# Moving the K-stack build from direct PSUM-to-stack engine copies to staged evacuation with a DRAM scratch round trip

A Trainium2 kernel in raw Bass, reviewed for correctness before it was run.

## The reference

~~~python
import numpy as np
import jax
import jax.numpy as jnp
def _softmax(x, axis=-1):
    return jax.nn.softmax(x, axis=axis)
def _gelu(x):
    return jax.nn.gelu(x, approximate=True)
def _silu(x):
    return jax.nn.silu(x)
def _sigmoid(x):
    return jax.nn.sigmoid(x)
def _layernorm(x, axis=-1, eps=1e-05):
    m = jnp.mean(x, axis=axis, keepdims=True)
    v = jnp.var(x, axis=axis, keepdims=True)
    return (x - m) / jnp.sqrt(v + eps)
def _scatter_add(tgt, idx, src, axis=0):
    return tgt.at[idx].add(src)
def _segment_sum(src, seg, n):
    return jax.ops.segment_sum(src, seg, n)
kernel_name = 'mk_xattn_seq_d1_seqx_r4_954da3'
def setup_inputs(seed: int=0):
    np.random.seed(seed)
    _w = jnp.asarray
    def _rec_inputs():
        import jax
        import jax.numpy as jnp
        _rk = jax.random.key(seed)
        x = -0.0003929 + 0.9999 * jax.random.normal(jax.random.fold_in(_rk, 1), (16, 112, 1024), jnp.float32)
        _lenS = 112 - jax.random.randint(jax.random.fold_in(_rk, 7), (16,), 0, max(1, 112 // 4) + 1, jnp.int32)
        _lenS2 = 375 - jax.random.randint(jax.random.fold_in(_rk, 8), (16,), 0, max(1, 375 // 4) + 1, jnp.int32)
        _ctx_4096P = jax.random.normal(jax.random.fold_in(_rk, 11), (16, 16, 1024), jnp.float32)
        _ctx_4096c = jax.random.dirichlet(jax.random.fold_in(_rk, 511), 0.3 * jnp.ones((16,), jnp.float32), (16, 375))
        _ctx_4096t = jnp.einsum('bsk,bkd->bsd', _ctx_4096c, _ctx_4096P)
        _ctx_4096t = _ctx_4096t * jax.lax.rsqrt(jnp.mean(jnp.square(_ctx_4096t)) + 1e-12) * 0.953939
        ctx_4096 = 2.81802e-05 + 1.00001 * (_ctx_4096t + 0.3 * jax.random.normal(jax.random.fold_in(_rk, 611), (16, 375, 1024), jnp.float32))
        return (x, ctx_4096)
    x, ctx_4096 = _rec_inputs()
    def _L0_xattn_setup():
        import jax, jax.numpy as jnp
        import numpy as np
        H = 1024
        NH = 32
        NKV = 8
        HD = H // NH
        R = 16
        SCALING = 32.0 / 16.0
        def _lora_linear(x, W, A, B):
            return x @ W + SCALING * (x @ A @ B)
        key = jax.random.key(seed)
        ks = jax.random.split(key, 16)
        d = {'hidden_states': jax.random.normal(ks[0], (4, 256, H), jnp.float32), 'traces': jax.random.normal(ks[1], (4, 256, H), jnp.float32), 'Wq': jax.random.normal(ks[2], (H, H), jnp.float32) * 0.02, 'Aq': jax.random.normal(ks[3], (H, R), jnp.float32) * 0.02, 'Bq': jax.random.normal(ks[4], (R, H), jnp.float32) * 0.02, 'Wk': jax.random.normal(ks[5], (H, NKV * HD), jnp.float32) * 0.02, 'Ak': jax.random.normal(ks[6], (H, R), jnp.float32) * 0.02, 'Bk': jax.random.normal(ks[7], (R, NKV * HD), jnp.float32) * 0.02, 'Wv': jax.random.normal(ks[8], (H, NKV * HD), jnp.float32) * 0.02, 'Av': jax.random.normal(ks[9], (H, R), jnp.float32) * 0.02, 'Bv': jax.random.normal(ks[10], (R, NKV * HD), jnp.float32) * 0.02, 'Wo': jax.random.normal(ks[11], (H, H), jnp.float32) * 0.02, 'Ao': jax.random.normal(ks[12], (H, R), jnp.float32) * 0.02, 'Bo': jax.random.normal(ks[13], (R, H), jnp.float32) * 0.02}
        return d
    _L0_xattn_all = _L0_xattn_setup()
    _L0_xattn_in = {k: v for k, v in _L0_xattn_all.items() if k in ('Wq', 'Aq', 'Bq', 'Wk', 'Ak', 'Bk', 'Wv', 'Av', 'Bv', 'Wo', 'Ao', 'Bo')}
    del _L0_xattn_all
    return {'x': x, 'ctx_4096': ctx_4096, 'L0_xattn_Wq': _L0_xattn_in['Wq'], 'L0_xattn_Aq': _L0_xattn_in['Aq'], 'L0_xattn_Bq': _L0_xattn_in['Bq'], 'L0_xattn_Wk': _L0_xattn_in['Wk'], 'L0_xattn_Ak': _L0_xattn_in['Ak'], 'L0_xattn_Bk': _L0_xattn_in['Bk'], 'L0_xattn_Wv': _L0_xattn_in['Wv'], 'L0_xattn_Av': _L0_xattn_in['Av'], 'L0_xattn_Bv': _L0_xattn_in['Bv'], 'L0_xattn_Wo': _L0_xattn_in['Wo'], 'L0_xattn_Ao': _L0_xattn_in['Ao'], 'L0_xattn_Bo': _L0_xattn_in['Bo']}
def reference(x, ctx_4096, L0_xattn_Wq, L0_xattn_Aq, L0_xattn_Bq, L0_xattn_Wk, L0_xattn_Ak, L0_xattn_Bk, L0_xattn_Wv, L0_xattn_Av, L0_xattn_Bv, L0_xattn_Wo, L0_xattn_Ao, L0_xattn_Bo):
    import jax
    import jax.numpy as jnp
    def _L0_xattn_ref(hidden_states, traces, Wq, Aq, Bq, Wk, Ak, Bk, Wv, Av, Bv, Wo, Ao, Bo):
        import jax, jax.numpy as jnp
        import numpy as np
        H = 1024
        NH = 32
        NKV = 8
        HD = H // NH
        R = 16
        SCALING = 32.0 / 16.0
        def _lora_linear(x, W, A, B):
            return x @ W + SCALING * (x @ A @ B)
        bsz, q_len, _ = hidden_states.shape
        t_len = traces.shape[1]
        groups = NH // NKV
        q = _lora_linear(hidden_states, Wq, Aq, Bq).reshape(bsz, q_len, NH, HD)
        q = jnp.transpose(q, (0, 2, 1, 3))
        k = _lora_linear(traces, Wk, Ak, Bk).reshape(bsz, t_len, NKV, HD)
        v = _lora_linear(traces, Wv, Av, Bv).reshape(bsz, t_len, NKV, HD)
        k = jnp.transpose(k, (0, 2, 1, 3))
        v = jnp.transpose(v, (0, 2, 1, 3))
        k = jnp.repeat(k, groups, axis=1)
        v = jnp.repeat(v, groups, axis=1)
        scores = jnp.einsum('bhqd,bhtd->bhqt', q, k) / jnp.sqrt(jnp.asarray(HD, q.dtype))
        attn = jax.nn.softmax(scores, axis=-1)
        context = jnp.einsum('bhqt,bhtd->bhqd', attn, v)
        context = jnp.transpose(context, (0, 2, 1, 3)).reshape(bsz, q_len, H)
        out = _lora_linear(context, Wo, Ao, Bo)
        return hidden_states + out
    x = _L0_xattn_ref(x, ctx_4096, L0_xattn_Wq, L0_xattn_Aq, L0_xattn_Bq, L0_xattn_Wk, L0_xattn_Ak, L0_xattn_Bk, L0_xattn_Wv, L0_xattn_Av, L0_xattn_Bv, L0_xattn_Wo, L0_xattn_Ao, L0_xattn_Bo)
    return x
_drawn_inputs = setup_inputs
def setup_inputs(seed=0):
    import zlib
    import numpy as np
    out = dict(_drawn_inputs(seed))
    spreads = {}
    factors = {'L0_xattn_Aq': 8.0, 'L0_xattn_Bq': 8.0, 'L0_xattn_Ak': 8.0, 'L0_xattn_Bk': 8.0}
    for name, (base, spread) in spreads.items():
        noise = np.random.default_rng([zlib.crc32(name.encode()), seed]).standard_normal(out[name].shape)
        drawn = base * np.exp(spread * noise) if base else spread * noise
        out[name] = jnp.asarray(drawn.astype(out[name].dtype))
    for name, factor in factors.items():
        out[name] = (out[name] * factor).astype(out[name].dtype)
    return out
~~~

## The kernel before

This version passed the check below.

Parts that the change does not touch are left out, as marked.

~~~python
from contextlib import ExitStack
import concourse.bass as bass
from concourse import mybir
ALU = mybir.AluOpType
ACT = mybir.ActivationFunctionType
AX = mybir.AxisListType
F32 = mybir.dt.float32
F32R = mybir.dt.float32r
B, NQ, H = 16, 112, 1024
NT = 375
NH, NKV, HD = 32, 8, 32
R = 16
LORA = 32.0 / 16.0
P = 128
KC = H // P
HALVES = 2
JH = NKV // HALVES
RH = NH // NKV
QH = RH * NQ
KVW = NKV * HD
TC = 3
TR = NT // TC
NTE = NT + 1
QG = 4
GROUPS = B // QG
QS = 4
SM = 1.0 / float(HD) ** 0.5
ROWS = B * NQ
OT = ROWS // P
BANK = 512
WBLK = H
assert TR * TC == NT and QH <= BANK and OT * P == ROWS and GROUPS * QG == B
STK = 3 * HD
NS = TC * JH
NN = JH * RH
STM = STK + 1
NAT = 0
STB = 2
TURN = 3
VA, VB = 4, 5
CTX = 6
DEN = 7
S_IN_DEN = (3, 5, 7, 9, 11)
FOLD = 2
FOLD_O = 4
DENSE = 4
OUT = (6, 4)
PLAN = sorted(
# ... lines 49 to 55 left out
COST = {"S": QH, "P": 4 * QH, "D": 4 * QH, "N": NTE, "M": 2 * NQ, "V": 3 * KVW, "T": 2 * NT, "K": 2.7 * NTE,
        "W": 2 * BANK, "O": 6 * BANK, "Z": 3 * BANK}
LAG = 3
OLAG = 4
# ... lines 60 to 91 left out
def score_bank(i):
    return DEN if i in S_IN_DEN else STB
def at_least(eng, sem, n):
    if not isinstance(n, int) or n > 0:
        eng.wait_ge(sem, n)
def xattn_kernel(nc, x, ctxt, Wq, Aq, Bq, Wk, Ak, Bk, Wv, Av, Bv, Wo, Ao, Bo, out):
    stack = ExitStack()
    with stack:
# ... lines 100 to 139 left out
        inv_rows, at = place("inv_rows", [NH, NQ], F32, at)
        attn = [None, None]
        for h in range(HALVES):
            attn[h], at = place(f"attn{h}", [P, RH, NQ], F32, at)
        assert at <= r_kv
        wk_hi, at = place("wk_hi", [P, KC, KVW], F32R, r_kv)
        wk_lo, at = place("wk_lo", [P, KC, KVW], F32R, at)
# ... lines 147 to 149 left out
        xt_lo, at = place("xt_lo", [P, KC, QG * NQ], F32R, at)
        ct_hi, at = place("ct_hi", [P, KC, NTE], F32R, r_ct)
        ct_lo, at = place("ct_lo", [P, KC, NTE], F32R, r_ct + KC * QG * NQ * 4)
        ctx_in, at = place("ctx_in", [TR, TC, H], F32, r_cin)
        wo_hi, at = place("wo_hi", [P, KC, H], F32R, r_kv)
        wo_lo, at = place("wo_lo", [P, KC, H], F32R, r_ct)
        assert at <= r_ks
        kst, v_sb = [None, None], [None, None]
        at = r_ks
        for par in range(2):
            kst[par], at = place(f"k_stack{par}", [P, NKV, NTE], F32R, at)
        at = r_v
        for par in range(2):
            v_sb[par], at = place(f"v{par}", [TR, TC, KVW], F32, at)
        x_in, at = place("x_in", [NQ, QG, H], F32, r_x)
        qev_hi, at = place("q_out_hi", [P, QG, RH, NQ], F32R, at)
        qev_lo, at = place("q_out_lo", [P, QG, RH, NQ], F32R, at)
        def staging(tag, at):
            raw = [None, None]
            wsum = [None, None]
            for par in range(2):
                raw[par], at = place(f"w_raw{tag}{par}", [P, WBLK], F32, at)
                wsum[par], at = place(f"w_sum{tag}{par}", [P, WBLK], F32, at)
            a_st, at = place(f"a_stack{tag}", [P, KC, P], F32R, at)
            b_st, at = place(f"b_stack{tag}", [P, H], F32R, at)
            return raw, wsum, a_st, b_st, at
        raw1, wsum1, ast1, bst1, at = staging("_qkv", r_ks)
        assert at <= r_x
        raw2, wsum2, ast2, bst2, at = staging("_o", r_x)
        assert at <= top[0]
        at_raw, at_hi, at_lo, inv, res = ([None, None] for _ in range(5))
        at_raw[0], at = place("attn_rows0", [P, KC, P], F32, r_ab)
        inv[0], at = place("inv_tile0", [P, KC, P], F32, at)
        assert at <= r_w
        at_hi[0], at = place("attn_hi0", [P, KC, P], F32R, max(r_cin, r_ct + KC * H * 4))
        at_lo[0], at = place("attn_lo0", [P, KC, P], F32R, at)
        assert at <= r_ks
        at_raw[1], at = place("attn_rows1", [P, KC, P], F32, r_w)
        at_hi[1], at = place("attn_hi1", [P, KC, P], F32R, at)
        at_lo[1], at = place("attn_lo1", [P, KC, P], F32R, at)
        assert at <= r_w + NKV * QH * 4
        inv[1], at = place("inv_tile1", [P, KC, P], F32, r_ks)
        res[1], at = place("residual1", [P, H], F32, at)
        res[0], at = place("residual0", [P, H], F32, r_ks + NKV * NTE * 4)
        ps = stack.enter_context(nc.psum_tensor("ps", [P, 8, BANK], F32))
        q_scr = nc.dram_tensor("q_scratch", [2, B, HALVES, P, QH], F32, kind="Internal").ap()
        at_scr = nc.dram_tensor("attn_scratch", [P, KC, ROWS], F32, kind="Internal").ap()
        den_scr = nc.dram_tensor("den_scratch", [NH, ROWS], F32, kind="Internal").ap()
        inv_scr = nc.dram_tensor("inv_scratch", [NH, ROWS], F32, kind="Internal").ap()
        def sem(name):
            return stack.enter_context(nc.semaphore(name))
        zeroed = sem("zeroed")
        ident_set = sem("ident_set")
        ones_row = sem("ones_row")
        a_loaded = sem("a_loaded")
        b_loaded = sem("b_loaded")
        raw_in = [sem("raw_in0"), sem("raw_in1")]
        a_placed_pad = sem("a_pads")
        a_placed = sem("a_placed")
# ... lines 209 to 220 left out
        xt_lo_set = sem("xt_lo_set")
        q_done = sem("q_done")
        q_hi_set = sem("q_hi_set")
        q_lo_set = sem("q_lo_set")
        q_stored = [sem("q_stored0"), sem("q_stored1")]
        ctx_loaded = sem("ctx_loaded")
        ct_turned = sem("ct_turned")
        ct_hi_set = sem("ct_hi_set")
        ct_lo_set = sem("ct_lo_set")
        k_done = sem("k_done")
        k_hi_set = sem("k_hi_set")
        k_lo_set = sem("k_lo_set")
        v_done = sem("v_done")
        v_set = sem("v_set")
        q_in = [[sem(f"q_in{h}{par}") for par in range(2)] for h in range(HALVES)]
        nat_done = sem("nat_done")
        max_done = sem("max_done")
        m_turned = sem("m_turned")
        m_neg = sem("m_neg")
        m_in = [sem("m_in0"), sem("m_in1")]
        st_done = sem("st_done")
        exp_done = sem("exp_done")
        pv_done = sem("pv_done")
        psum_added = sem("prob_sums")
        den_done = sem("den_done")
# ... lines 246 to 271 left out
        W_ALL = [
            (Wq, Aq, Bq, H), (Wk, Ak, Bk, KVW), (Wv, Av, Bv, KVW), (Wo, Ao, Bo, H),
        ]
        W_O = 3
        FIRST_BLOCK = [0, KC, KC + 2, KC + 4, 2 * KC + 4]
        QKV_BLOCKS = FIRST_BLOCK[W_O]
        A_LOADS = [16, 32, 48, 48 + 16 * NKV]
        B_LOADS = [16 * 4 * (w + 1) for w in range(4)]
        RAW_LOADS = []
# ... lines 281 to 311 left out
        def store_den(eng, n, b, h):
            eng.wait_ge(den_copied, n + 1)
            rows = den_scr.rearrange("(j h r) n -> h j r n", j=JH, h=HALVES)
            eng.dma_start(rows[h, :, :, bass.ds(b * NQ, NQ)],
                          den_sb[0:P:HD, :].rearrange("j (r q) -> j r q", r=RH)).then_inc(den_stored, 16)
        def load_den(eng, b):
            eng.dma_start(den_rows[:, :], den_scr[:, bass.ds(b * NQ, NQ)]).then_inc(den_in, 16)
        def store_inv(eng, b):
            eng.wait_ge(inv_set, b + 1)
            eng.dma_start(inv_scr[:, bass.ds(b * NQ, NQ)], inv_rows[:, :]).then_inc(inv_stored, 16)
        def load_residual(eng, pair, par):
            if not isinstance(pair, int) or pair > 0:
                eng.wait_ge(out_stored[par], 16 * pair)
            eng.dma_start(res[par][:, :], x_rows[bass.ds((2 * pair + par) * P, P), :]).then_inc(res_in[par], 16)
        @block.sync
        def _(sp):
            def load_ab(w):
# ... lines 329 to 343 left out
                for quad in range(4):
                    sp.dma_start(b_in[32 * quad:32 * quad + R, 0:width], Bm).then_inc(b_loaded, 16)
            def load_raw(w, n):
                W = W_ALL[w][0]
# ... lines 348 to 351 left out
                if w == W_O:
                    half, r = n // RH, n % RH
                    for j in range(JH):
                        row = ((half * JH + j) * RH + r) * HD
                        sp.dma_start(raw[g % 2][j * HD:(j + 1) * HD, :], W[row:row + HD, :]).then_inc(raw_in[g % 2], 16)
                elif w == 0:
                    sp.dma_start(raw[g % 2][:, :], W[n * P:(n + 1) * P, :]).then_inc(raw_in[g % 2], 16)
# ... lines 359 to 362 left out
            def load_x(g):
                for half in range(2):
                    load_x_half(g, half)
            def load_x_half(g, half):
                cols = slice(half * H // 2, (half + 1) * H // 2)
                sp.dma_start(x_in[:, :, cols], x[bass.ds(g * QG, QG), :, cols].rearrange("b q n -> q b n")
                             ).then_inc(x_loaded[half], 16)
            def load_ctx(b):
                sp.dma_start(ctx_in[:, :, :],
# ... lines 372 to 404 left out
            with sp.Fori(1, GROUPS - 1) as g:
                next_x(g)
                for n in range(QS):
                    store_q(g, n)
            for n in range(QS):
                store_q(GROUPS - 1, n)
            def load_q(pair, off, h):
                b = 2 * pair + off
                for n, hl in enumerate((0, 1, 0)):
                    sp.dma_start(qst[off % 2][32 * n:32 * n + HD, h * JH:(h + 1) * JH, :].bitcast(F32),
                                 q_scr[hl, bass.ds(b, 1), h, :, :].rearrange("b (j d) n -> d (b j) n", d=HD)
                                 ).then_inc(q_in[h][off % 2], 16)
            sp.wait_ge(q_done, GROUPS * 2 * RH)
            load_q(0, 0, 0)
            sp.wait_ge(ct_turned, KC)
            load_ctx(1)
            load_q(0, 0, 1)
            load_q(0, 1, 0)
            load_q(0, 1, 1)
            for par in range(2):
                sp.wait_ge(q_stored[par], GROUPS * QS // 2 * 32)
            def store_attn(b, h):
                sp.wait_ge(attn_set, 2 * b + h + 1)
                sp.dma_start(at_scr[:, h * RH:(h + 1) * RH, bass.ds(b * NQ, NQ)], attn[h][:, :, :]
                             ).then_inc(attn_stored[h], 16)
            def load_inv(t, par):
                for j in range(JH):
                    sp.dma_start(inv[par][j * HD:(j + 1) * HD, :, :],
                                 inv_scr[j * KC:(j + 1) * KC, bass.ds(t * P, P)].partition_broadcast(HD)
                                 ).then_inc(inv_in[par], 16)
            def load_attn(pair, par):
                t = 2 * pair + par
                if isinstance(pair, int) and pair < 2:
                    for h in range(HALVES):
                        sp.wait_ge(attn_stored[h], 16 * 5)
                    sp.wait_ge(inv_stored, 16 * 5)
                if not isinstance(pair, int) or pair > 0:
                    sp.wait_ge(at_lo_set, t - 1)
                sp.dma_start(at_raw[par][:, :, :], at_scr[:, :, bass.ds(t * P, P)]).then_inc(at_in[par], 16)
                load_inv(t, par)
            def step(pair, off, has):
                b = 2 * pair + off
                for h in range(HALVES):
                    if "W0" in has[h]:
                        load_attn(0, 0)
                    if "W1" in has[h]:
                        sp.wait_ge(st_done, NS * 2 * (B - 1))
                        load_attn(0, 1)
                        load_residual(sp, 0, 1)
                    for kind, i, k in half_order(h, has[h]):
                        if kind == "A":
                            store_attn(b - 1 + h, 1 - h)
                        elif kind == "D":
                            store_den(sp, 2 * b + h - 1, b - 1 + h, 1 - h)
                            if "G" in has[h]:
                                load_den(sp, b - 1)
                        elif kind == "J":
                            store_inv(sp, b - 1)
                        elif kind == "K" and i == 1 and k == 0 and "C" in has[h]:
                            sp.wait_ge(ct_turned, (b + 3) * KC)
                            load_ctx(b + 3)
                        elif kind == "M":
                            sp.wait_ge(m_neg, 2 * (b + 1) + h + 1)
                            sp.dma_start(qst[(off + 1) % 2][STK:STM, h * JH:(h + 1) * JH, :].bitcast(F32)
                                         .rearrange("p j (r q) -> p (j r) q", r=RH),
                                         neg_max[:, h, :].bitcast(F32)).then_inc(m_in[h], 16)
                        elif kind == "W" and i + 1 in range(2, KC):
                            load_raw(W_O, i + 1)
                        elif kind == "Z" and (i, k) == (0, 0):
                            load_attn(1, 0)
                        elif kind == "E" and "Q" in has[h]:
                            sp.wait_ge(st_done, NS * (2 * b + h + 1))
                            load_q(pair, off + 2, h)
            def wo_factors():
                load_raw(W_O, 0)
# ... lines 480 to 482 left out
            store_attn(B - 1, 1)
            sp.wait_ge(st_done, NS * 2 * B)
            load_residual(sp, 0, 0)
            for h in range(HALVES):
                sp.wait_ge(attn_stored[h], 16 * B)
            sp.wait_ge(inv_stored, 16 * (B - 1))
# ... lines 489 to 495 left out
        def _(pool):
# ... lines 497 to 511 left out
            for par in range(2):
                pool.memset(kst[par][STK:STM, :, :].bitcast(F32), 1.0).then_inc(ones_row, 1)
                pool.wait_ge(ones_row, par + 1)
            pool.wait_ge(q_done, GROUPS * 2 * RH)
            for par, t in enumerate((ct_hi, ct_lo)):
                pool.memset(t[:, :, NT:NTE].bitcast(F32), 0.0).then_inc(ones_row, 1)
                pool.wait_ge(ones_row, par + 3)
            def step(pair, off, has):
                b = 2 * pair + off
                for h in range(HALVES):
                    n = 2 * b + h
                    for kind, i, k in half_order(h, has[h]):
                        if kind == "S" and i == 2 * JH - 1:
                            at_least(pool, den_done, n)
                            pool.wait_ge(exp_done, NS * n + 2 * JH)
                            pool.tensor_tensor(prob_sum[:, :, :], probs[:, 0, :, :], probs[:, 1, :, :], ALU.add
                                               ).then_inc(psum_added, 1)
                        elif kind == "S" and i == NS - 1:
                            pool.wait_ge(psum_added, 2 * n + 1)
                            pool.wait_ge(exp_done, NS * (n + 1))
                            pool.tensor_tensor(prob_sum[:, :, :], prob_sum[:, :, :], probs[:, 2, :, :], ALU.add
                                               ).then_inc(psum_added, 1)
# ... lines 534 to 537 left out
        def _(pe):
# ... lines 539 to 581 left out
            def q_chunk(g, c, after={}):
                if isinstance(g, int) and g == 0 and c in (4, 5):
                    pe.wait_ge(q_lo_set, c - 3)
                elif c >= 1:
                    pe.wait_ge(q_lo_set, g * 2 * RH + c - 1)
                for k in range(KC):
# ... lines 588 to 590 left out
                    if c == 2 * RH - 1:
                        if k == KC - 1:
                            mm.then_inc(q_done, 1)
                        if isinstance(g, int) and g == GROUPS - 1:
                            turn_ctx(0, k)
                        else:
                            turn_x(g + 1, k)
                    if k in after:
                        after[k]()
                if c < 2 * RH - 1:
                    mm.then_inc(q_done, 1)
            def turn_ctx(b, k):
                if k == 0:
                    pe.wait_ge(ctx_loaded, 16 * (b + 1))
                bank = ct_bank(b, k)
                if bank != TURN:
                    at_least(pe, ct_lo_set, k - 1)
                elif k == 0:
                    pe.wait_ge(k_lo_set, NKV * b)
                else:
                    pe.wait_ge(ct_lo_set, b * KC + k)
                for t in range(TC):
                    mm = pe.transpose(ps[:, bank, t * TR:(t + 1) * TR], ctx_in[:, t, k * P:(k + 1) * P],
                                      ident[0:TR, 0:TR])
                mm.then_inc(ct_turned, 1)
            def q_first(k):
                wait_lo(pe, k)
                pe.wait_ge(xt_lo_set, k + 1)
                for c in range(4):
                    mm = q_piece(0, c, k)
                    if k == KC - 1:
# ... lines 622 to 643 left out
            pe.wait_ge(q_lo_set, GROUPS * 2 * RH - 1)
            wait_qkv(pe)
            pe.wait_ge(ones_row, 4)
            def step(pair, off, has):
                b = 2 * pair + off
                cur, nxt = off % 2, (off + 1) % 2
                for h in range(HALVES):
                    n = 2 * b + h
                    m = 2 * (b + 1) + h
                    for kind, i, k in half_order(h, has[h]):
                        if kind == "V":
                            if k == 0 and i == 0:
                                at_least(pe, k_lo_set, NKV * (b + 1) + JH)
                            dst = ps[0:TR, VA + i // 2, (i % 2) * KVW:(i % 2 + 1) * KVW]
                            rows = slice(i * TR, (i + 1) * TR)
                            pe.matmul(dst, ct_hi[:, k, rows], wv_hi[:, k, :], start=(k == 0 and i != 1), stop=False,
                                      skip_group_check=True)
                            pe.matmul(dst, ct_hi[:, k, rows], wv_lo[:, k, :], start=False, stop=False,
                                      skip_group_check=True)
                            mm = pe.matmul(dst, ct_lo[:, k, rows], wv_hi[:, k, :], start=False,
                                           stop=(k == KC - 1), skip_group_check=True)
                            if k == KC - 1 and i >= 1:
                                mm.then_inc(v_done, 1)
                        elif kind == "T":
                            turn_ctx(b + 2, i)
                        elif kind == "K":
                            if k == 0:
                                at_least(pe, v_set, 2 * (b + 1) + 2)
                                if i == 1:
                                    pe.wait_ge(ct_lo_set, (b + 3) * KC)
                            if i == 0:
                                pe.wait_ge(ct_lo_set, (b + 2) * KC + k + 1)
                            cols = slice(i * P, (i + 1) * P)
                            mm = mm3(ps[:, (VA, TURN)[i], 0:NTE], wk_hi[:, k, cols], wk_lo[:, k, cols],
                                     ct_hi[:, k, :], ct_lo[:, k, :], k == 0, k == KC - 1)
                            if k == KC - 1:
                                mm.then_inc(k_done, 1)
                        elif kind == "S":
# ... lines 682 to 684 left out
                            if i == 0:
                                at_least(pe, exp_done, NS * n - 1)
                            elif i == S_IN_DEN[0]:
                                at_least(pe, den_copied, n)
                            else:
                                pe.wait_ge(exp_done, NS * n + same[-1] + 1)
                            if i == S_IN_DEN[0] and isinstance(n, int) and n == 0:
                                pe.wait_ge(a_lo, W_O + 1)
                            g, c = h * JH + i % JH, i // JH
                            pe.matmul(ps[0:TR, score_bank(i), 0:QH], kst[cur][0:STM, g, c * TR:(c + 1) * TR],
                                      qst[cur][0:STM, g, :], start=True, stop=True).then_inc(st_done, 1)
                        elif kind == "N":
                            if i == 0:
                                pe.wait_ge(q_in[h][nxt], 48 * (pair + (off + 1) // 2 + 1))
                                pe.wait_ge(k_lo_set, JH * (m + 1))
                                at_least(pe, m_neg, m)
                            at_least(pe, max_done, NN * m + i - 1)
                            g, rr = h * JH + i // RH, i % RH
                            mm = pe.matmul(ps[0:NQ, NAT + i % 2, 0:NTE], qst[nxt][0:STK, g, rr * NQ:(rr + 1) * NQ],
                                           kst[nxt][0:STK, g, :], start=True, stop=True)
                            mm.then_inc(nat_done, 1)
                        elif kind == "M":
                            pe.wait_ge(max_done, NN * (m + 1))
                            pe.transpose(ps[0:JH * RH, NAT, 0:NQ], maxima[:, h, :], ident[0:NQ, 0:NQ]
                                         ).then_inc(m_turned, 1)
                        elif kind == "P":
                            pe.wait_ge(exp_done, NS * n + JH * (i + 1))
                            if i == 0:
                                at_least(pe, attn_set, n)
                                pe.wait_ge(v_set, 2 * (b + 1))
                            for j in range(JH):
                                g = h * JH + j
                                mm = pe.matmul(ps[HD * j:HD * (j + 1), CTX, 0:QH],
                                               v_sb[cur][:, i, g * HD:(g + 1) * HD], probs[:, i, j, :],
                                               start=(i == 0), stop=(i == TC - 1))
                            mm.then_inc(pv_done, 1)
# ... lines 721 to 772 left out
        def _(act):
            def ab_hi(w, bank):
                a_st, b_st = (ast2, bst2) if w == W_O else (ast1, bst1)
                width = W_ALL[w][3]
                act.wait_ge(b_loaded, B_LOADS[w])
                at_least(act, folded, FIRST_BLOCK[w])
                act.activation(b_st[:, 0:width], b_in[:, 0:width], ACT.Copy).then_inc(b_hi, 1)
                act.wait_ge(a_turned, w + 1)
                act.activation(a_st[:, :, :].rearrange("p k n -> p (k n)"),
                               ps[:, bank:bank + 2, :].rearrange("p a n -> p (a n)"), ACT.Copy, scale=LORA
                               ).then_inc(a_hi, 1)
            def block_hi(w, n):
                g = FIRST_BLOCK[w] + n
                act.wait_ge(w_summed, g + 1)
                hi, lo = w_block(w, n)
                act.activation(hi, (wsum2 if w == W_O else wsum1)[g % 2][:, :], ACT.Copy).then_inc(w_hi, 1)
            def x_hi(g, k):
                act.wait_ge(xt_turned, g * KC + k + 1)
                act.activation(xt_hi[:, k, :], ps[:, NAT + k % 2, 0:QG * NQ], ACT.Copy).then_inc(xt_hi_set, 1)
            def q_hi(g, c):
                if c % 2 == 0:
                    at_least(act, q_stored[c // 2 % 2], 32 * (QS // 2 * g + c // 4))
                act.wait_ge(q_done, g * 2 * RH + c + 1)
                act.activation(qev_hi[:, :, c % RH, :],
                               ps[:, q_bank(g, c), 0:QG * NQ].rearrange("p (b q) -> p b q", b=QG), ACT.Copy
                               ).then_inc(q_hi_set, 1)
            def ctx_hi(b, k):
                act.wait_ge(ct_turned, b * KC + k + 1)
                act.activation(ct_hi[:, k, 0:NT], ps[:, ct_bank(b, k), 0:NT], ACT.Copy).then_inc(ct_hi_set, 1)
            def k_hi(b, par, half, j):
                act.wait_ge(k_done, 2 * b + half + 1)
                at_least(act, st_done, NS * (2 * (b - 2) + half + 1))
                for quad in range(2):
                    op = act.activation(kst[par][HD * quad:HD * (quad + 1), half * JH + j, :],
                                        ps[HD * j:HD * (j + 1), (VA, TURN)[half], 0:NTE], ACT.Copy)
                op.then_inc(k_hi_set, 1)
            ab_hi(0, FOLD)
            for k in range(KC):
                x_hi(0, k)
                block_hi(0, k)
            q_hi(0, 0)
            q_hi(0, 1)
            ab_hi(1, FOLD)
            for c in range(2, 5):
                q_hi(0, c)
            block_hi(1, 0)
            block_hi(1, 1)
            q_hi(0, 5)
# ... lines 821 to 838 left out
            def step(pair, off, has):
                b = 2 * pair + off
                cur, nxt = off % 2, (off + 1) % 2
                for h in range(HALVES):
                    n = 2 * b + h
                    m = 2 * (b + 1) + h
                    for kind, i, k in half_order(h, has[h]):
                        if kind == "V" and k == KC - 1 and i >= 1:
                            act.wait_ge(v_done, 2 * (b + 1) + i)
                            wide = 2 * KVW if i == 1 else KVW
                            c0 = 0 if i == 1 else 2
                            act.activation(v_sb[nxt][:, c0:i + 1, :].rearrange("p c n -> p (c n)"),
                                           ps[0:TR, VA + i // 2, 0:wide], ACT.Copy).then_inc(v_set, 1)
                        elif kind == "T":
                            ctx_hi(b + 2, i)
                        elif kind == "E0":
                            k_hi(b + 2, cur, 0, i)
                        elif kind == "E1":
                            k_hi(b + 1, nxt, 1, i)
                        elif kind == "S":
                            c, j = i // JH, i % JH
                            act.wait_ge(st_done, NS * n + i + 1)
                            at_least(act, pv_done, 3 * n + c - 2)
                            at_least(act, psum_added, 2 * n - (1 if c < 2 else 0))
                            act.activation(probs[:, c, j, :], ps[0:TR, score_bank(i), 0:QH], ACT.Exp, scale=SM
                                           ).then_inc(exp_done, 1)
                        elif kind == "D":
                            copy_den(n - 1)
                        elif kind == "M":
                            act.wait_ge(m_turned, m + 1)
                            at_least(act, m_in[h], 16 * (b + 1))
                            act.activation(neg_max[:, h, :], ps[0:JH * RH, NAT, 0:NQ], ACT.Copy, scale=-1.0
                                           ).then_inc(m_neg, 1)
                        elif kind == "W":
                            block_hi(W_O, i)
                            if i == OLAG - 1:
                                split(0, 0)
                        elif kind == "O" and i == 3:
                            split(0, 1)
                        elif kind == "Z" and (i, k) == (1, 0):
                            split(1, 0)
            def copy_den(n):
                act.wait_ge(den_done, n + 1)
                at_least(act, den_stored, 16 * n)
                act.activation(den_sb[:, :], ps[:, DEN, 0:QH], ACT.Copy).then_inc(den_copied, 1)
            def split(pair, par):
                t = 2 * pair + par
                act.wait_ge(at_normal, t + 1)
                at_least(act, o_done, 2 * (t - 1))
                act.activation(at_hi[par][:, :, :], at_raw[par][:, :, :], ACT.Copy).then_inc(at_hi_set, 1)
            def store_tile(pair, par):
                t = 2 * pair + par
                act.wait_ge(o_added, 2 * t + 2)
                act.dma_start(out_rows[bass.ds(t * P, P), :], res[par][:, :]).then_inc(out_stored[par], 16)
            def wo_factors():
                for par in range(2):
# ... lines 895 to 917 left out
        def _(dve):
# ... lines 919 to 926 left out
            def ab_lo(w, bank):
# ... lines 928 to 937 left out
                dve.scalar_tensor_tensor(out=st, in0=ps[rows, bank:bank + 2, :].rearrange("p a n -> p (a n)"),
                                         scalar=LORA, in1=st, op0=ALU.mult, op1=ALU.subtract).then_inc(a_lo, 1)
            def block_sum(w, n, bank):
                g = FIRST_BLOCK[w] + n
# ... lines 942 to 957 left out
            def block_lo(w, n):
# ... lines 959 to 962 left out
                hi, lo = w_block(w, n)
                dve.tensor_tensor(lo, (wsum2 if w == W_O else wsum1)[g % 2][:, :], hi, ALU.subtract
                                  ).then_inc(w_lo[0], 1)
            def x_lo(g, k):
                dve.wait_ge(xt_hi_set, g * KC + k + 1)
                dve.tensor_tensor(xt_lo[:, k, :], ps[:, NAT + k % 2, 0:QG * NQ], xt_hi[:, k, :], ALU.subtract
                                  ).then_inc(xt_lo_set, 1)
            def q_lo(g, c):
                dve.wait_ge(q_hi_set, g * 2 * RH + c + 1)
                dve.tensor_tensor(qev_lo[:, :, c % RH, :],
                                  ps[:, q_bank(g, c), 0:QG * NQ].rearrange("p (b q) -> p b q", b=QG),
                                  qev_hi[:, :, c % RH, :], ALU.subtract).then_inc(q_lo_set, 1)
            def ctx_lo(b, k):
                dve.wait_ge(ct_hi_set, b * KC + k + 1)
                dve.tensor_tensor(ct_lo[:, k, 0:NT], ps[:, ct_bank(b, k), 0:NT], ct_hi[:, k, 0:NT], ALU.subtract
                                  ).then_inc(ct_lo_set, 1)
            def k_lo(b, par, half, j):
                dve.wait_ge(k_hi_set, NKV * b + half * JH + j + 1)
                dve.tensor_tensor(kst[par][2 * HD:3 * HD, half * JH + j, :],
                                  ps[HD * j:HD * (j + 1), (VA, TURN)[half], 0:NTE],
                                  kst[par][0:HD, half * JH + j, :], ALU.subtract).then_inc(k_lo_set, 1)
            ab_place(0)
            ab_lo(0, FOLD)
            for k in range(KC):
                x_lo(0, k)
                block_sum(0, k, FOLD)
                if k:
                    block_lo(0, k - 1)
            block_lo(0, KC - 1)
            ab_place(1)
            q_lo(0, 0)
            q_lo(0, 1)
            ab_lo(1, FOLD)
# ... lines 996 to 1023 left out
            def invert(b):
                dve.wait_ge(den_in, 16 * (b + 1))
                at_least(dve, inv_stored, 16 * b)
                dve.reciprocal(inv_rows[:, :], den_rows[:, :]).then_inc(inv_set, 1)
            def copy_attn(b, n, h):
                dve.wait_ge(pv_done, TC * (n + 1))
                at_least(dve, attn_stored[h], 16 * b)
                dve.tensor_copy(attn[h][:, :, :].rearrange("p r q -> p (r q)"), ps[:, CTX, 0:QH]
                                ).then_inc(attn_set, 1)
            def step(pair, off, has):
                b = 2 * pair + off
                cur = off % 2
                for h in range(HALVES):
                    n = 2 * b + h
                    m = 2 * (b + 1) + h
                    for kind, i, k in half_order(h, has[h]):
                        if kind == "T":
                            ctx_lo(b + 2, i)
                        elif kind == "F0":
                            k_lo(b + 2, cur, 0, i)
                        elif kind == "F1":
                            k_lo(b + 1, (off + 1) % 2, 1, i)
                        elif kind == "N":
                            dve.wait_ge(nat_done, NN * m + i + 1)
                            dve.tensor_reduce(maxima[:, h, i:i + 1], ps[0:NQ, NAT + i % 2, 0:NT], AX.X,
                                              ALU.max).then_inc(max_done, 1)
                        elif kind == "I":
                            invert(b - 1)
                        elif kind == "A":
                            copy_attn(b - 1 + h, n - 1, 1 - h)
                        elif kind == "W":
                            block_sum(W_O, i, FOLD_O)
                            if i % 2 == 1:
                                block_lo(W_O, i - 1)
                            if i == OLAG - 1:
                                normalise(0, 0)
                                split(0, 0)
                        elif kind == "O" and i == 3:
                            normalise(0, 1)
                            split(0, 1)
                        elif kind == "Z" and (i, k) == (1, 0):
                            normalise(1, 0)
                            split(1, 0)
# ... lines 1067 to 1099 left out
_INS = ['x', 'ctx_4096', 'L0_xattn_Wq', 'L0_xattn_Aq', 'L0_xattn_Bq', 'L0_xattn_Wk', 'L0_xattn_Ak', 'L0_xattn_Bk',
        'L0_xattn_Wv', 'L0_xattn_Av', 'L0_xattn_Bv', 'L0_xattn_Wo', 'L0_xattn_Ao', 'L0_xattn_Bo']
_OUTS = [((B, NQ, H), 'float32')]
def kernel(**inputs):
# ... lines 1104 to 1109 left out
    for name in _INS:
        a = _np.ascontiguousarray(inputs[name])
        arrays[f"in_{name}_dram"] = a
        args.append(nc.dram_tensor(f"in_{name}_dram", a.shape, _mybir.dt.from_np(a.dtype), kind="ExternalInput").ap())
    for i, (shape, dtype) in enumerate(_OUTS):
        dt = _mybir.dt.from_np(_np.dtype(dtype))
        args.append(nc.dram_tensor(f"out_{i}_dram", shape, dt, kind="ExternalOutput").ap())
# ... lines 1117 to 1120 left out
~~~

## The change

The old code built each batch's stacked K operand (hi, hi, lo on partitions 0 to 95) with two ScalarE copies and one VectorE subtract per head. The new code evacuates a whole half of K, 128 partitions by 376 columns, with one ScalarE copy and one VectorE subtract into `kev_hi`/`kev_lo`. It stores the halves to `k_scratch` and lets the DMA queue re-lay them into `kst`, as the Q path already does. This takes most of the K instructions off ScalarE and VectorE, and it reuses SBUF that the Q phase no longer needs.

~~~diff
--- before.py
+++ after.py
@@ -163,8 +163,9 @@
             v_sb[par], at = place(f"v{par}", [TR, TC, KVW], F32, at)
         x_in, at = place("x_in", [NQ, QG, H], F32, r_x)
         qev_hi, at = place("q_out_hi", [P, QG, RH, NQ], F32R, at)
         qev_lo, at = place("q_out_lo", [P, QG, RH, NQ], F32R, at)
+        x_end = at
         def staging(tag, at):
             raw = [None, None]
             wsum = [None, None]
             for par in range(2):
@@ -175,9 +176,13 @@
             return raw, wsum, a_st, b_st, at
         raw1, wsum1, ast1, bst1, at = staging("_qkv", r_ks)
         assert at <= r_x
         raw2, wsum2, ast2, bst2, at = staging("_o", r_x)
-        assert at <= top[0]
+        kev_hi, kev_lo = [None, None], [None, None]
+        for half in range(HALVES):
+            kev_hi[half], at = place(f"k_out_hi{half}", [P, NTE], F32R, at)
+            kev_lo[half], at = place(f"k_out_lo{half}", [P, NTE], F32R, at)
+        assert at <= top[0], (at, x_end, top[0])
         at_raw, at_hi, at_lo, inv, res = ([None, None] for _ in range(5))
         at_raw[0], at = place("attn_rows0", [P, KC, P], F32, r_ab)
         inv[0], at = place("inv_tile0", [P, KC, P], F32, at)
         assert at <= r_w
@@ -192,8 +197,9 @@
         res[1], at = place("residual1", [P, H], F32, at)
         res[0], at = place("residual0", [P, H], F32, r_ks + NKV * NTE * 4)
         ps = stack.enter_context(nc.psum_tensor("ps", [P, 8, BANK], F32))
         q_scr = nc.dram_tensor("q_scratch", [2, B, HALVES, P, QH], F32, kind="Internal").ap()
+        k_scr = nc.dram_tensor("k_scratch", [2, B, HALVES, P, NTE], F32, kind="Internal").ap()
         at_scr = nc.dram_tensor("attn_scratch", [P, KC, ROWS], F32, kind="Internal").ap()
         den_scr = nc.dram_tensor("den_scratch", [NH, ROWS], F32, kind="Internal").ap()
         inv_scr = nc.dram_tensor("inv_scratch", [NH, ROWS], F32, kind="Internal").ap()
         def sem(name):
@@ -229,8 +235,10 @@
         ct_lo_set = sem("ct_lo_set")
         k_done = sem("k_done")
         k_hi_set = sem("k_hi_set")
         k_lo_set = sem("k_lo_set")
+        k_stored = [sem("k_stored0"), sem("k_stored1")]
+        k_in = [[sem(f"k_in{h}{par}") for par in range(2)] for h in range(HALVES)]
         v_done = sem("v_done")
         v_set = sem("v_set")
         q_in = [[sem(f"q_in{h}{par}") for par in range(2)] for h in range(HALVES)]
         nat_done = sem("nat_done")
@@ -413,8 +421,23 @@
                 for n, hl in enumerate((0, 1, 0)):
                     sp.dma_start(qst[off % 2][32 * n:32 * n + HD, h * JH:(h + 1) * JH, :].bitcast(F32),
                                  q_scr[hl, bass.ds(b, 1), h, :, :].rearrange("b (j d) n -> d (b j) n", d=HD)
                                  ).then_inc(q_in[h][off % 2], 16)
+            def store_k(b, half):
+                sp.wait_ge(k_lo_set, 2 * b + half + 1)
+                for hl, t in ((0, kev_hi[half]), (1, kev_lo[half])):
+                    sp.dma_start(k_scr[hl, bass.ds(b, 1), half, :, :].rearrange("b p n -> p (b n)"),
+                                 t[:, :].bitcast(F32)).then_inc(k_stored[half], 16)
+            def load_k(b, par, half):
+                sp.wait_ge(k_stored[half], 32 * (b + 1))
+                if half == 0:
+                    at_least(sp, st_done, NS * (2 * (b - 2) + 1))
+                else:
+                    at_least(sp, st_done, NS * (2 * (b - 2) + 2))
+                for n, hl in enumerate((0, 0, 1)):
+                    sp.dma_start(kst[par][HD * n:HD * (n + 1), half * JH:(half + 1) * JH, :].bitcast(F32),
+                                 k_scr[hl, bass.ds(b, 1), half, :, :].rearrange("b (j d) n -> d (b j) n", d=HD)
+                                 ).then_inc(k_in[half][par], 16)
             sp.wait_ge(q_done, GROUPS * 2 * RH)
             load_q(0, 0, 0)
             sp.wait_ge(ct_turned, KC)
             load_ctx(1)
@@ -459,8 +482,16 @@
                             if "G" in has[h]:
                                 load_den(sp, b - 1)
                         elif kind == "J":
                             store_inv(sp, b - 1)
+                        elif kind == "F0" and i == 0:
+                            store_k(b + 2, 0)
+                        elif kind == "F0" and i == JH - 1:
+                            load_k(b + 2, off % 2, 0)
+                        elif kind == "F1" and i == 0:
+                            store_k(b + 1, 1)
+                        elif kind == "F1" and i == JH - 1:
+                            load_k(b + 1, (off + 1) % 2, 1)
                         elif kind == "K" and i == 1 and k == 0 and "C" in has[h]:
                             sp.wait_ge(ct_turned, (b + 3) * KC)
                             load_ctx(b + 3)
                         elif kind == "M":
@@ -605,9 +636,9 @@
                 bank = ct_bank(b, k)
                 if bank != TURN:
                     at_least(pe, ct_lo_set, k - 1)
                 elif k == 0:
-                    pe.wait_ge(k_lo_set, NKV * b)
+                    pe.wait_ge(k_lo_set, 2 * b)
                 else:
                     pe.wait_ge(ct_lo_set, b * KC + k)
                 for t in range(TC):
                     mm = pe.transpose(ps[:, bank, t * TR:(t + 1) * TR], ctx_in[:, t, k * P:(k + 1) * P],
@@ -652,9 +683,9 @@
                     m = 2 * (b + 1) + h
                     for kind, i, k in half_order(h, has[h]):
                         if kind == "V":
                             if k == 0 and i == 0:
-                                at_least(pe, k_lo_set, NKV * (b + 1) + JH)
+                                at_least(pe, k_lo_set, 2 * (b + 1) + 1)
                             dst = ps[0:TR, VA + i // 2, (i % 2) * KVW:(i % 2 + 1) * KVW]
                             rows = slice(i * TR, (i + 1) * TR)
                             pe.matmul(dst, ct_hi[:, k, rows], wv_hi[:, k, :], start=(k == 0 and i != 1), stop=False,
                                       skip_group_check=True)
@@ -695,9 +726,9 @@
                                       qst[cur][0:STM, g, :], start=True, stop=True).then_inc(st_done, 1)
                         elif kind == "N":
                             if i == 0:
                                 pe.wait_ge(q_in[h][nxt], 48 * (pair + (off + 1) // 2 + 1))
-                                pe.wait_ge(k_lo_set, JH * (m + 1))
+                                pe.wait_ge(k_in[h][nxt], 48 * (pair + (off + 1) // 2 + 1))
                                 at_least(pe, m_neg, m)
                             at_least(pe, max_done, NN * m + i - 1)
                             g, rr = h * JH + i // RH, i % RH
                             mm = pe.matmul(ps[0:NQ, NAT + i % 2, 0:NTE], qst[nxt][0:STK, g, rr * NQ:(rr + 1) * NQ],
@@ -798,15 +829,12 @@
                                ).then_inc(q_hi_set, 1)
             def ctx_hi(b, k):
                 act.wait_ge(ct_turned, b * KC + k + 1)
                 act.activation(ct_hi[:, k, 0:NT], ps[:, ct_bank(b, k), 0:NT], ACT.Copy).then_inc(ct_hi_set, 1)
-            def k_hi(b, par, half, j):
+            def k_hi(b, half):
                 act.wait_ge(k_done, 2 * b + half + 1)
-                at_least(act, st_done, NS * (2 * (b - 2) + half + 1))
-                for quad in range(2):
-                    op = act.activation(kst[par][HD * quad:HD * (quad + 1), half * JH + j, :],
-                                        ps[HD * j:HD * (j + 1), (VA, TURN)[half], 0:NTE], ACT.Copy)
-                op.then_inc(k_hi_set, 1)
+                at_least(act, k_stored[half], 32 * b)
+                act.activation(kev_hi[half][:, :], ps[:, (VA, TURN)[half], 0:NTE], ACT.Copy).then_inc(k_hi_set, 1)
             ab_hi(0, FOLD)
             for k in range(KC):
                 x_hi(0, k)
                 block_hi(0, k)
@@ -850,12 +878,12 @@
                             act.activation(v_sb[nxt][:, c0:i + 1, :].rearrange("p c n -> p (c n)"),
                                            ps[0:TR, VA + i // 2, 0:wide], ACT.Copy).then_inc(v_set, 1)
                         elif kind == "T":
                             ctx_hi(b + 2, i)
-                        elif kind == "E0":
-                            k_hi(b + 2, cur, 0, i)
-                        elif kind == "E1":
-                            k_hi(b + 1, nxt, 1, i)
+                        elif kind == "E0" and i == 0:
+                            k_hi(b + 2, 0)
+                        elif kind == "E1" and i == 0:
+                            k_hi(b + 1, 1)
                         elif kind == "S":
                             c, j = i // JH, i % JH
                             act.wait_ge(st_done, NS * n + i + 1)
                             at_least(act, pv_done, 3 * n + c - 2)
@@ -975,13 +1003,12 @@
             def ctx_lo(b, k):
                 dve.wait_ge(ct_hi_set, b * KC + k + 1)
                 dve.tensor_tensor(ct_lo[:, k, 0:NT], ps[:, ct_bank(b, k), 0:NT], ct_hi[:, k, 0:NT], ALU.subtract
                                   ).then_inc(ct_lo_set, 1)
-            def k_lo(b, par, half, j):
-                dve.wait_ge(k_hi_set, NKV * b + half * JH + j + 1)
-                dve.tensor_tensor(kst[par][2 * HD:3 * HD, half * JH + j, :],
-                                  ps[HD * j:HD * (j + 1), (VA, TURN)[half], 0:NTE],
-                                  kst[par][0:HD, half * JH + j, :], ALU.subtract).then_inc(k_lo_set, 1)
+            def k_lo(b, half):
+                dve.wait_ge(k_hi_set, 2 * b + half + 1)
+                dve.tensor_tensor(kev_lo[half][:, :], ps[:, (VA, TURN)[half], 0:NTE], kev_hi[half][:, :],
+                                  ALU.subtract).then_inc(k_lo_set, 1)
             ab_place(0)
             ab_lo(0, FOLD)
             for k in range(KC):
                 x_lo(0, k)
@@ -1038,12 +1065,12 @@
                     m = 2 * (b + 1) + h
                     for kind, i, k in half_order(h, has[h]):
                         if kind == "T":
                             ctx_lo(b + 2, i)
-                        elif kind == "F0":
-                            k_lo(b + 2, cur, 0, i)
-                        elif kind == "F1":
-                            k_lo(b + 1, (off + 1) % 2, 1, i)
+                        elif kind == "F0" and i == 0:
+                            k_lo(b + 2, 0)
+                        elif kind == "F1" and i == 0:
+                            k_lo(b + 1, 1)
                         elif kind == "N":
                             dve.wait_ge(nat_done, NN * m + i + 1)
                             dve.tensor_reduce(maxima[:, h, i:i + 1], ps[0:NQ, NAT + i % 2, 0:NT], AX.X,
                                               ALU.max).then_inc(max_done, 1)
~~~

## The check

The check is the build for the chip, then a run in the instruction-level simulator with its race detector on. The run must end, and the outputs must be finite and agree with the reference within bounds. The ways it can end:

A. it passes
B. a data race: two accesses to the same memory (SBUF, PSUM or DRAM) that nothing orders, a PSUM bank conflict among them
C. a semaphore race: a wait that different increments can meet, or an increment or clear that is not ordered with a wait and can change what the wait sees
D. deadlock or hang: instructions wait on each other for ever, whether the build finds the cycle, the simulator stops, or the run times out
E. NaN or inf turns up in an output or on the way
F. wrong values: finite, but they differ from the reference by more than the check allows
G. a read of memory that was never written or still holds another tile's data, or an access out of bounds
H. the build refuses the kernel: no space, an operand or instruction that the hardware rules do not allow, or a check of the builder such as low-precision accumulation
I. the chip stops the program with an error

## The review, before the run

**Placement of the new buffers (least trusted).** `kev_*` starts where `staging("_o", r_x)` ends.
- That staging takes 4·4096 + 4096 + 4096 = 24576 bytes, so the four kev tiles (1504 bytes each) cover r_x+24576 to r_x+30592.
- From the same base, `x_in` takes 16384 bytes and `qev_hi` 7168, so `qev_lo` covers r_x+23552 to r_x+30720.
- All four kev tiles therefore lie inside `qev_lo`. `x_end` is recorded but appears only in the assert message.

The last Q stores must have finished reading `qev_lo` before the first K evacuation.
- Each `q_stored[par]` ends at GROUPS·QS//2·32 = 256.
- For the last group, `q_hi` waits for at most 32·(2·3+1) = 224 per parity. The stores of chunks 4–5 and 6–7 are not covered.
- The first evacuation is `k_hi(0, 0)`, in the step with b = −2. It waits for `k_done` ≥ 1, and `at_least(act, k_stored[half], 32 * b)` emits nothing at b = 0.
- `k_done` comes from TensorE, whose visible waits before the steps are `q_lo_set` ≥ 31, `wait_qkv` and `ones_row` ≥ 4. Its first K matmuls add `ct_lo_set`. None of these follows the completion of the last Q stores (chunks 4–5 and 6–7 of the last group).
- `sp.wait_ge(q_stored[par], GROUPS * QS // 2 * 32)` sits on the sync queue. The first K traffic that queue issues afterwards is `store_k`, which itself comes after `k_hi` and `k_lo`.

So ScalarE's write of `kev_hi[0]` and VectorE's write of `kev_lo[0]` appear unordered against the DMA reads of `qev_lo`. The old `k_hi` wrote `kst`, which lies elsewhere.

The possible rescue is ScalarE's `wo_factors`, whose hidden body starts `for par in range(2):` and may wait for `q_stored`. It helps only if it runs before the b = −2 step. As a function defined after `step`, it more likely runs after the prologue steps.

**Semaphore counts.**
- `k_lo_set` now counts 2 per batch, in the order (b,0), (b,1). The waits `2 * b` in `turn_ctx` and `2 * (b + 1) + 1` for V match the old 8·b and 8·(b+1)+4. A leftover old-scale wait in hidden code would hang, but none is visible.
- `k_stored[half]` rises by 32 per batch, and `load_k` waits for 32·(b+1). The next store is issued only after `k_hi` has seen the previous total.
- `k_in[h][par]` rises by 48 per load. For off = 0 the wait is 48·(pair+1) on parity 1; for off = 1 it is 48·(pair+2) on parity 0. Both match.

**kst reuse.** `load_k` waits for `st_done` ≥ NS·(2(b−2)+1) or +2. Those are the S matmuls of batch b−2 for that half, and its N matmuls precede them on TensorE. The ones row is partition 96, which the loads do not touch. Safe.

**kev reuse in steady state.** ScalarE waits for 32·b before overwriting, and VectorE follows through `k_hi_set`. Safe.

**PSUM.** VectorE reads the bank only after `k_hi_set`. TensorE returns to VA or TURN only after `k_lo_set`. No bank collision.

**Queue order.** F0's load needs S matmuls from half 0 of the same step, and F1's load needs batch b−1 complete. Half-1 N needs the F1 load from half 0. No cycle found.

**Layout and numerics.** Partition j·32+d is split by `(j d)` into d on partitions and j on the free axis. The order (0,0,1) gives hi, hi, lo against Q's hi, lo, hi, as before. Rounding to F32R still happens at the ScalarE and VectorE outputs. The padding column comes from zeroed context.

**Space.** The kev end lies below `x_end`, so the assert should hold.

Chances: A 0.25, B 0.62, C 0.02, D 0.04, E 0.01, F 0.03, G 0.01, H 0.02, I 0.00.

Forecast: B

## The result

The version failed with a data race.

~~~text
RaceCondition: Single-core race (core 0)
WRITE(k_out_hi0_97) without proper synchronization with prior op READ(q_out_lo_84) that updates q_stored0 to 256, but this WRITE only waited on q_stored0 >= 224. The prior op is SDMA packets on HWDGE queue of SP (qSPDynamicHW) engines 0,1,2,3,4,5,6,7,8,9,10,11,12,13,14,15 (#77 on engine 0).
Prior Instruction I-278 :  SP DMACopy out=[dt.float32@q_scratch_set+3268608:[[448, 128], [114688, 4], [1, 224]]] in=[dt.float32@q_out_lo_84_set:[[1792, 128], [448, 4], [1, 224]]] queue=qSPDynamicHW mode=Copy oob_is_err=True cce_op=AluOpType.bypass single_packet=False ant_dge_precooked=True  update:S[q_stored0]+=16
Current Instruction I-4817 : ACT Activation wait:S[k_done]>=1 out=[dt.float32r@k_out_hi0_97_set:[[376, 128], [1, 376]]] in=[dt.float32@ps_set+2048:[[4096, 128], [1, 376]], 0, 1, 0] func=ActivationFunctionType.Copy  update:S[k_hi_set]++1
~~~

## The repair

A later version passed the same check. Against the failing version:

~~~diff
--- before.py
+++ after.py
@@ -422,23 +422,20 @@
                     sp.dma_start(qst[off % 2][32 * n:32 * n + HD, h * JH:(h + 1) * JH, :].bitcast(F32),
                                  q_scr[hl, bass.ds(b, 1), h, :, :].rearrange("b (j d) n -> d (b j) n", d=HD)
                                  ).then_inc(q_in[h][off % 2], 16)
             def store_k(b, half):
                 sp.wait_ge(k_lo_set, 2 * b + half + 1)
                 for hl, t in ((0, kev_hi[half]), (1, kev_lo[half])):
                     sp.dma_start(k_scr[hl, bass.ds(b, 1), half, :, :].rearrange("b p n -> p (b n)"),
                                  t[:, :].bitcast(F32)).then_inc(k_stored[half], 16)
             def load_k(b, par, half):
+                at_least(sp, st_done, NS * (2 * (b - 2) + half + 1))
                 sp.wait_ge(k_stored[half], 32 * (b + 1))
-                if half == 0:
-                    at_least(sp, st_done, NS * (2 * (b - 2) + 1))
-                else:
-                    at_least(sp, st_done, NS * (2 * (b - 2) + 2))
                 for n, hl in enumerate((0, 0, 1)):
                     sp.dma_start(kst[par][HD * n:HD * (n + 1), half * JH:(half + 1) * JH, :].bitcast(F32),
                                  k_scr[hl, bass.ds(b, 1), half, :, :].rearrange("b (j d) n -> d (b j) n", d=HD)
                                  ).then_inc(k_in[half][par], 16)
             sp.wait_ge(q_done, GROUPS * 2 * RH)
             load_q(0, 0, 0)
             sp.wait_ge(ct_turned, KC)
             load_ctx(1)
             load_q(0, 0, 1)
@@ -913,21 +910,21 @@
                 t = 2 * pair + par
                 act.wait_ge(at_normal, t + 1)
                 at_least(act, o_done, 2 * (t - 1))
                 act.activation(at_hi[par][:, :, :], at_raw[par][:, :, :], ACT.Copy).then_inc(at_hi_set, 1)
             def store_tile(pair, par):
                 t = 2 * pair + par
                 act.wait_ge(o_added, 2 * t + 2)
                 act.dma_start(out_rows[bass.ds(t * P, P), :], res[par][:, :]).then_inc(out_stored[par], 16)
             def wo_factors():
-                for par in range(2):
-                    act.wait_ge(q_stored[par], GROUPS * QS // 2 * 32)
                 ab_hi(W_O, CTX)
+            for par in range(2):
+                act.wait_ge(q_stored[par], GROUPS * QS // 2 * 32)
             run_steps(act, step, wo_factors)
             copy_den(2 * B - 1)
             store_den(act, 2 * B - 1, B - 1, 1)
             split(1, 1)
             for par in range(2):
                 store_tile(0, par)
                 load_residual(act, 1, par)
             act.wait_ge(den_stored, 16 * 2 * B)
             act.wait_ge(inv_set, B - 1)
~~~

## Which parts matter

Each of these was run through the same check:

- only the part of the repair at lines 431 to 435 (from `sp.wait_ge(k_stored[half], 32 * (b + 1))`) of the failing version: failed with a data race, as before
- only the part of the repair at lines 922 to 925 (from `for par in range(2):`) of the failing version: passed the check

## Why

**Where the bytes meet.** The change places the four `kev_*` tiles right after `staging("_o", r_x)`. That staging takes four 4096-byte blocks, then 4096 bytes for `a_stack` and 4096 for `b_stack`, or 24576 bytes. From the same base, `x_in` (16384) and `qev_hi` (7168) put `qev_lo` at r_x+23552. If `place` adds no padding, `kev_hi[0]` starts 1024 bytes into `qev_lo`. It covers elements 256 to 631 of its 1792-element row, and the last of the four tiles ends at element 1759. `x_end` is recorded but nothing enforces it.

**Who still reads there.** I-278 stores from `q_out_lo` to offset 3268608 of `q_scratch`.
- One step of the first index is 16·2·128·448 = 1835008, which leaves 1433600.
- That is 12 batches of 114688 plus one half of 57344.
- So the store is the low part of batches 12 to 15, half 1, first two heads of the group: chunks 4 and 5 of the last Q group.
- Each of its runs is 224 elements with a step of 448. The run at 448 to 671 meets `kev_hi[0]`'s 256 to 631.

**What ScalarE had waited for.** In `q_hi`, group 3 with c = 4 waits on `q_stored[0]` for 32·(2·3+1) = 224, and c = 6 waits on `q_stored[1]` for the same value. Each wait covers only the stores before the current pair. The stores of chunks 4–5 and 6–7 then raise the two counts to 256.

The reported write waits for `k_done` ≥ 1 and reads `ps_set+2048`, which is bank 4, or `VA`. It is therefore `k_hi(0, 0)`, issued in the step with b = −2. There `at_least(act, k_stored[half], 32 * b)` emits nothing. No path from the Q store's completion reaches this write, hence "only waited on q_stored0 >= 224".

The sync queue does wait for 256 on both semaphores. That orders its own later DMAs, not ScalarE. ScalarE's own wait for 256 stood in `wo_factors`, where it protected the Wo staging that begins at the same `r_x`. The tool's message shows that ScalarE had not reached that wait before I-4817. The new tiles are written earlier than anything that wait was placed to guard.

**What repairs it.** The hunk at lines 922 to 925 takes the `for par in range(2):` loop out of `wo_factors` and puts it ahead of `run_steps(act, step, wo_factors)`. Run alone, it passed. ScalarE now sees 256 on both semaphores before any step, so every store from `qev_hi` and `qev_lo` has completed. VectorE's write of `kev_lo` follows through `k_hi_set`. `ab_hi(W_O, CTX)` stays covered, because the wait only moved earlier. This is a cure: a real wait on the completion of the reading DMAs.

**What does not.** The hunk at lines 431 to 435 puts the `st_done` wait ahead of the `k_stored` wait and folds two branches into `half + 1`, with the same values. It runs on the sync queue. Run alone, it still failed with a data race.

**Not settled.** The tool stopped at one pair. By the same arithmetic, `kev_hi[0]` also meets the chunk 6–7 reads at elements 256 to 447. The remaining tiles lie in `qev_lo` too, but no message shows those pairs. The cost of the earlier wait is not shown.

## On a chip

Yes, when the timing is unlucky: ScalarE could overwrite part of `qev_lo` before the store reads it, and `q_scratch` would then hold K values as the low part of Q for some of batches 12 to 15, with no error raised. The missing order rests on the code, and "DMA: Bandwidth & Descriptors" in the Trainium skill says that only the full completion count shows a transfer is finished. How often the store would still be in flight when the first K evacuation starts is not shown.

## The review in hindsight

The forecast was right, and the reported pair is the one the review named: `kev_hi[0]` against the DMA reads of `qev_lo`. Two pieces of arithmetic decided it. One laid both layouts out from `r_x` in bytes. The other evaluated `q_hi`'s wait for the last group: "`q_hi` waits for at most 32·(2·3+1) = 224 per parity." The message repeats 224 against 256.

The review also refused to count the sync queue's wait for 256 as protection for ScalarE. It judged correctly that `wo_factors` probably ran too late, although its body was left out.

The overlap was argued tile against tile. It did not work out which columns the chunk 4–5 store reads, and the 448-element step over 224-element runs could have left a gap. `kev_hi[0]` spans 376 elements, more than the 224-element gap, so the conclusion stands.

## What to carry to other kernels

When a change gives a buffer an address that an earlier phase used, lay out both phases in bytes from the common base and list every reader of the old bytes, DMA stores included. Then evaluate the writing engine's waits at its first write: a reuse wait inside a double-buffered loop stops short of the last stores (224 of 256 here), and a reuse wait of 32·b emits nothing at b = 0. A full wait on another queue, or later on the same engine, does not by itself order that first write. If such a wait already guards the region for another buffer, check that it comes before the new writer too.
